# A change to a kernel

A Trainium2 kernel in raw Bass for eight cores. Each change is traced through the code before it is run; then its result is given, and at the end why.

## The inputs

From the reference program:

~~~python
kernel_name = 'mk_vit_tower_cls_d1_tok_img4096_r4_7762e8'
~~~

The reference program's inputs, by name, type and shape, before any split over the cores:

~~~text
x: float32 [32, 128, 64, 2]
cls_tok: float32 [1, 1, 1024]
L0_tok_log_dt: float32 [128, 2]
L0_tok_Lambda: float32 [64, 2]
L0_attn_wq: float32 [1024, 1024]
L0_attn_wk: float32 [256, 1024]
L0_attn_wv: float32 [256, 1024]
L0_attn_wo: float32 [1024, 1024]
L0_ffn_bases: int8 [4, 1024, 1024]
L0_ffn_alphas: float32 [4, 1024, 1]
~~~

## The kernel

This version passes the check below. Parts that the changes do not touch are left out, as marked.

~~~python
import math
from contextlib import ExitStack
import numpy as np
import concourse.bass as bass
from concourse import mybir
F32 = mybir.dt.float32
F32R = mybir.dt.float32r
BF16 = mybir.dt.bfloat16
ALU = mybir.AluOpType
ACT = mybir.ActivationFunctionType
AX = mybir.AxisListType
P = 128
NCORES = 8
BATCH = 32
NB = BATCH // NCORES
T = 128
H = T
D = 1024
NS = 64
IC = D // P
HD = 32
GROUPS = 4
KVW = 256
ROWS = NB * T
NA, NC, ND = 16, 8, 8
NBT = NC * ND
EPS_TOK = 1e-7
EPS_LN = 1e-5
TWO_PI = 2.0 * math.pi
MAGIC = 1.5 * 2.0**23
TURN = 6.283185
FAR = 1.0e30
ROOT_SCALE = HD ** -0.25
K = 4
OB = P // K
NPARTS = 3
PW = 256
RING = 4
PANELS = 14
V_PANEL, K_PANEL, Q_PANEL, O_PANEL, F_PANEL = 0, 1, 2, 6, 10
HC = 8
STEPS = H // HC
XK = 3
QUARTER = STEPS // 4
CW = 32
def host_constants(core):
# ... lines 47 to 50 left out
    exps = np.tile(e.astype(np.float32), (P, 1))
# ... lines 52 to 58 left out
    c["delta"] = np.tile(np.eye(OB, dtype=np.float32), (K, 1))
# ... lines 60 to 64 left out
    cos, sin = ROOT_SCALE * np.cos(emb).T, ROOT_SCALE * np.sin(emb).T
    sin = np.concatenate([-sin[: HD // 2], sin[HD // 2:]])
    c["rope"] = np.concatenate([np.tile(cos, (4, 1)), np.tile(sin, (4, 1))], axis=1).astype(np.float32)
    return c
def need(engine, semaphore, value):
    if value > 0:
        engine.wait_ge(semaphore, value)
def quarter_columns(t, blocks, quarter):
    return t[:, blocks, :].rearrange("p i (b q h) -> p i b q h", b=NB, q=4)[:, :, :, quarter, :]
def load_rows(sp, mem, io, steps, dst, loaded):
    for k in range(XK):
        sp.wait_ge(mem["tok_stored"][k], 16 * len(range(k, steps.stop, XK)))
    first, count = steps.start % QUARTER * HC * NB, len(steps) * HC * NB
    src = io["x_tok"][steps.start * HC:steps.stop * HC].rearrange("h b n -> (h b) n")
    sp.dma_start(dst[first:first + count, :], src).then_inc(loaded, 16)
def prelude(nc, mem, io, block, scope):
    CHUNKS = D // P
    PER = P // OB
    NBASE = 4
    DEEP = 3
    LATE = 6
    START = (0, 2 * QUARTER - 1, 3 * QUARTER - 1)
    SQUARE, NORM, RSTD = 1, 2, 5
    TURN_AFTER = (8, 11, STEPS - 1)
    HIGH_AFTER = (8, 12, STEPS - 1)
    LOW_AFTER = 11
    after = lambda i, lag: [t for t, first in enumerate(START) if min(first + lag, STEPS - 1) == i]
    before = lambda i, lag: [t for t, first in enumerate(START) if min(first + lag, STEPS) == i]
    PANEL_AFTER = (0, 1)
    SPLIT_AFTER = (9, 5)
    SECOND_LOW_AFTER = 9
    CHUNK_AFTER = {2: LATE, 5: LATE + 1}
    STORE_AFTER = {1: 2, 6: 3}
    ROWS_AFTER = {4: 0, 9: 1, 12: 2}
    A_QUARTERS = {1: 1, 4: 2, 7: 3}
    with ExitStack() as ctx:
        sb = lambda n, s, d=F32: ctx.enter_context(nc.sbuf_tensor(n, s, d))
        sem = lambda n: scope.enter_context(nc.semaphore(n))
        NE = ND + NC + NA
        NSMALL = 2 + NE + 11
# ... lines 105 to 114 left out
        SZ = {"D": H * ND, "C": H * NC, "A": H * NA}
        OFF = {"D": 0, "C": H * ND, "A": H * (ND + NC)}
# ... lines 117 to 131 left out
        inv = early(1, 11 * H, H)
        w1, w2 = early(1, 12 * H, H * NB), early(0, 0, H * NB)
        ut = early(0, H * NB, H * NB)
        m = sb("m", [P, 2, 2, H])
        cr = sb("cr", [P, 2, H])
        cp = sb("cp", [P, 2, H])
        U2 = sb("U2", [P, H * NB])
        work = sb("work", [P, 4 * DEEP, HC * NBT])
        B1, B2, G, G2 = ([work[:, DEEP * k + i, :] for i in range(DEEP)] for k in range(4))
        whole = work[:].rearrange("p k n -> p (k n)")
        PAIRS = HC // 2
        xk = [(mem["last_tokens"] if i == (STEPS - 1) % XK else sb(f"xk{i}", [P, PAIRS * NBT]))[:, 0:PAIRS * NBT]
              for i in range(XK)]
        NBLK = D // OB
# ... lines 146 to 161 left out
        pW = [ctx.enter_context(nc.psum_tensor(f"pW{i}", [P, IC, P], F32)) for i in range(2)]
# ... lines 163 to 165 left out
        pD = ctx.enter_context(nc.psum_tensor("pD", [P, H * ND], F32))
        pU = ctx.enter_context(nc.psum_tensor("pU", [P, 512], F32))
        pG = ctx.enter_context(nc.psum_tensor("pG", [P, 512], F32))
# ... lines 169 to 227 left out
        def tile_parts(t, half):
            i = slice(4 * half, 4 * half + 4)
            if t == 0:
                return mem["ch"][:, i, :], mem["cl"][:, i, :], pX[half][:, 0:4 * CW].rearrange("p (i c) -> p i c", i=4)
            return (quarter_columns(mem["th"], i, t - 1), quarter_columns(mem["tl"], i, t - 1),
                    pX[half].rearrange("p (i h b) -> p i b h", i=4, b=NB))
        tile_rows = lambda t: slice(0, CW) if t == 0 else slice(0, P)
        grid = lambda v, ne: v.rearrange("p (h e) -> p h e", e=ne)
        E0 = {"D": 0, "C": ND, "A": ND + NC}
        NEXP = {"D": ND, "C": NC, "A": NA}
# ... lines 238 to 240 left out
        A_CUTS = 4
        a_cut = lambda t, k: t[:, SZ["A"] // A_CUTS * k:SZ["A"] // A_CUTS * (k + 1)]
        def outer(v, n):
            e0, ne = E0[n], NEXP[n]
            return (v.unsqueeze(2).broadcast_to([P, H, ne]),
                    eshift[:, e0:e0 + ne].unsqueeze(1).broadcast_to([P, H, ne]))
        cut = lambda t, i, n: grid(t[:, i * HC * n:(i + 1) * HC * n], n)
        def b_product(C, Dd, i):
            return (cut(C, i, NC).unsqueeze(3).broadcast_to([P, HC, NC, ND]),
                    cut(Dd, i, ND).unsqueeze(2).broadcast_to([P, HC, NC, ND]))
        def g_product(U, A, i):
            return (cut(U, i, NB).unsqueeze(3).broadcast_to([P, HC, NB, NA]),
                    cut(A, i, NA).unsqueeze(2).broadcast_to([P, HC, NB, NA]))
        b_view = lambda t: t.rearrange("p (h c d) -> p h c d", h=HC, c=NC)
        g_view = lambda t: t.rearrange("p (h c a) -> p h c a", h=HC, c=NB)
        @block.sync
        def _(sp):
# ... lines 258 to 264 left out
            def store_weights(p):
                sp.wait_ge(wf_copied, 2 * p + 2)
                sp.dma_start(io["wf"][p], wfs[p % 2][:]).then_inc(wf_stored[p % 2], 16)
            store_weights(0)
            store_weights(1)
            for name in ("ident", "mask", "rope"):
                sp.dma_start(mem[name][:], io[name]).then_inc(mem["const_loaded"], 16)
            sp.dma_start(mem["xc"][:], io["cls"].partition_broadcast(P)).then_inc(mem["xc_loaded"], 16)
            def load_quarter(q):
                steps = range(QUARTER * q, QUARTER * (q + 1))
                if q < 2:
                    sp.wait_ge(wf_stored[q % 2], 32)
                    load_rows(sp, mem, io, steps, rows[q + 1], rows_loaded[q])
                else:
                    sp.wait_ge(turned, 2)
                    load_rows(sp, mem, io, steps if q == 2 else steps[:-1], mem["xn"][q - 2], mem["rows_loaded"][q - 2])
# ... lines 281 to 293 left out
        def _(pool):
            G_ = nc.gpsimd
            def load_bases(c):
                need(pool, wf_ready, c - NBASE + 1)
                pool.dma_start(base[c % NBASE][:], io["bases"][:, PER * c:PER * (c + 1)]).then_inc(
                    base_loaded[c % NBASE], 16)
# ... lines 300 to 304 left out
            def make_pick(chunks):
                cols = slice(NPARTS * PER * chunks.start, NPARTS * PER * chunks.stop)
                shape = [P, cols.stop - cols.start, OB]
                G_.tensor_tensor(pick[:, cols], deltab[:].unsqueeze(1).broadcast_to(shape),
                                 v[:, cols].unsqueeze(2).broadcast_to(shape), ALU.mult).then_inc(pick_ready, 1)
            pool.wait_ge(parts_ready, 1)
            make_pick(range(0, 2))
# ... lines 312 to 326 left out
            def scale_a2(quarter):
                v = a_cut(A2, quarter)
                G_.tensor_tensor(v, v, a_cut(mpart("A"), quarter), ALU.mult).then_inc(a2_scaled, 1)
# ... lines 330 to 333 left out
            def norm_parts(i):
                for t in before(i, RSTD):
                    r = tile_rows(t)
                    pool.wait_ge(var_ready, t + 1)
                    G_.tensor_tensor(rstd[r], var[r], mem["minus_half"][r], ALU.pow).then_inc(rstd_ready, 1)
# ... lines 339 to 361 left out
            def magnitudes(name):
                for e in range(NEXP[name]):
                    last = nc.scalar.activation(grid(mpart(name), NEXP[name])[:, :, e], a[:, 0, :], ACT.Exp,
                                                scale=eshift[:, E0[name] + e:E0[name] + e + 1])
                last.then_inc(mag_ready, 1)
            def copy_weights(n):
                p = n // 2
                act.wait_ge(wf_ready, n + 1)
                if n % 2 == 0:
                    need(act, wf_stored[p % 2], 16 * (p // 2))
                nc.scalar.activation(wfs[p % 2][:, :, P * (n % 2):P * (n % 2) + P], pW[min(n, LATE) % 2 if n < LATE else 1][:],
                                     ACT.Copy).then_inc(wf_copied, 1)
# ... lines 374 to 404 left out
            def high_parts(t):
                for half in range(2):
                    act.wait_ge(turned, 2 * t + half + 1)
                    high, _, source = tile_parts(t, half)
                    nc.scalar.activation(high, source, ACT.Copy).then_inc(high_ready, 1)
# ... lines 410 to 455 left out
        def _(dve):
            n = [0]
            def link(ins):
                n[0] += 1
                ins.then_inc(chain, 1)
                dve.wait_ge(chain, n[0])
            V = nc.vector
            dve.wait_ge(loaded, 32)
            V.tensor_tensor(lam2[:, 0:1], lam[:, 0:1], lam[:, 0:1], ALU.mult)
            link(V.tensor_tensor(lam2[:, 1:2], lam[:, 1:2], lam[:, 1:2], ALU.mult))
            V.tensor_tensor(lam2[:, 0:1], lam2[:, 0:1], lam2[:, 1:2], ALU.add)
            dve.wait_ge(dt_ready, 1)
            link(V.tensor_scalar(g[:, 0:1], lam[:, 0:1], 0.0, None, ALU.is_gt))
            for i in range(2):
                V.tensor_scalar(a[:, i, :], dt[:, i, :], lam[:, i:i + 1], None, ALU.mult)
            link(V.tensor_scalar(g[:, 4:5], g[:, 0:1], -2.0, 1.0, ALU.mult, ALU.add))
            link(V.tensor_scalar(z[:, 0], a[:], g[:, 4:5], None, ALU.mult))
            V.tensor_scalar(z[:, 1], z[:, 0], float(D), None, ALU.mult).then_inc(z_ready, 1)
# ... lines 474 to 476 left out
            for k, name in enumerate("DCA"):
                e = slice(E0[name], E0[name] + NEXP[name])
                last = V.tensor_scalar(eshift[:, e], exps[:, e], g[:, k + 1:k + 2], None, ALU.add)
            last.then_inc(a_ready, 1)
            dve.wait_ge(alpha_loaded, 32)
# ... lines 482 to 493 left out
            link(V.tensor_tensor(grid(pD[:], ND), *outer(turns_p, "D"), ALU.mult))
            link(V.tensor_scalar(k_d, pD[:], MAGIC, MAGIC, ALU.add, ALU.subtract))
            V.tensor_tensor(D2, pD[:], k_d, ALU.subtract).then_inc(d_phase, 1)
            dve.wait_ge(z_ready, 1)
            yv = pU[:].rearrange("p (s r h) -> p s r h", s=2, r=2)
            V.tensor_scalar(yv[:, 0], z[:, :, 1, :], 1.0 / TWO_PI, None, ALU.mult)
            link(V.tensor_scalar(yv[:, 1], z[:, :, 1, :], 0.5 / TWO_PI, None, ALU.mult))
            link(V.tensor_scalar(k_y, pU[:], MAGIC, MAGIC, ALU.add, ALU.subtract))
            V.tensor_tensor(phase_y[:], pU[:], k_y, ALU.subtract).then_inc(y_phase, 1)
            dve.wait_ge(a_phase, 1)
            V.tensor_scalar(whole[:, 0:SZ["A"]], A2, MAGIC, MAGIC, ALU.add, ALU.subtract).then_inc(a_round, 1)
            f_c = part("C")
            link(V.tensor_tensor(grid(f_c, NC), *outer(turns_p, "C"), ALU.mult))
            halves = [f_c[:, 512 * k:512 * k + 512] for k in range(2)]
            V.tensor_scalar(pU[:], halves[0], MAGIC, MAGIC, ALU.add, ALU.subtract)
            link(V.tensor_scalar(pG[:], halves[1], MAGIC, MAGIC, ALU.add, ALU.subtract))
            V.tensor_tensor(halves[0], halves[0], pU[:], ALU.subtract)
            link(V.tensor_tensor(halves[1], halves[1], pG[:], ALU.subtract))
# ... lines 512 to 516 left out
            dve.wait_ge(tanh2_ready, 2)
            V.tensor_scalar(ps, tanh, 1.0, None, ALU.add)
            link(V.tensor_scalar(qs, tanh, -1.0, 1.0, ALU.mult, ALU.add))
            dve.wait_ge(half2_ready, 1)
            link(V.tensor_tensor(ws, half2, ps, ALU.mult))
# ... lines 522 to 527 left out
            V.scalar_tensor_tensor(vs[:, 0], m[:, 0, 1], lam[:, 0:1], xs[:, 0], ALU.mult, ALU.subtract)
            V.scalar_tensor_tensor(vs[:, 1], m[:, 0, 1], lam[:, 1:2], xs[:, 1], ALU.mult, ALU.add)
            u_den = ps[:, 1]
            link(V.tensor_scalar(u_den, tanh2, -1.0, 1.0, ALU.mult, ALU.add))
            link(V.tensor_tensor(u_den, half2[:, 1], u_den, ALU.mult))
            link(V.tensor_tensor(u_den, u_den, tanh2, ALU.add))
            link(V.scalar_tensor_tensor(den, u_den, lam2[:, 0:1], root2, ALU.mult, ALU.add))
            link(V.tensor_tensor(ps[:, 0], den, qs[:, 0], ALU.mult))
            link(V.reciprocal(inv, ps[:, 0]))
            V.tensor_tensor(qs[:, 1], inv, qs[:, 1], ALU.mult)
            V.tensor_tensor(xs, m[:, :, 0], vs[:, 0:1].broadcast_to([P, 2, H]), ALU.mult)
            link(V.tensor_tensor(cr[:], m[:, :, 0], vs[:, 1:2].broadcast_to([P, 2, H]), ALU.mult))
            V.tensor_tensor(cp[:, 0], xs[:, 0], cr[:, 1], ALU.add)
            link(V.tensor_tensor(cp[:, 1], xs[:, 1], cr[:, 0], ALU.subtract))
            F = ws
            link(V.tensor_tensor(F, cp[:], qs[:, 1:2].broadcast_to([P, 2, H]), ALU.mult))
            per_image = lambda t: t.unsqueeze(2).broadcast_to([P, H, NB])
            wv = lambda t: grid(t, NB)
            dve.wait_ge(w_loaded, 48)
            V.scalar_tensor_tensor(wv(pU[:]), per_image(F[:, 1]), signs[:, 8:9], wv(w1), ALU.mult, ALU.mult)
# ... lines 548 to 558 left out
            def scale_a1(quarter):
                v = a_cut(A1[:], quarter)
                V.tensor_tensor(v, v, a_cut(mpart("A"), quarter), ALU.mult).then_inc(a1_scaled, 1)
            dve.wait_ge(a_sin, 1)
            scale_a1(0)
            def low_parts(t):
                for half in range(2):
                    dve.wait_ge(high_ready, 2 * t + half + 1)
                    high, low, source = tile_parts(t, half)
                    V.tensor_tensor(low, source, high.bitcast(F32), ALU.subtract).then_inc(low_ready, 1)
            for i in range(STEPS):
# ... lines 570 to 586 left out
                dve.wait_ge(g2_ready, i + 1)
                V.tensor_tensor(G[u], pG[:], G2[u], ALU.add).then_inc(g_ready, 1)
            low_parts(1)
            mem["low_of_last_rows"] = lambda: low_parts(2)
        @block.tensor
        def _(pe):
            def weights(n):
                pe.wait_ge(pick_ready, 1 if n < 2 else 2)
                pe.wait_ge(base_loaded[n % NBASE], 16 * (n // NBASE + 1))
                need(pe, wf_copied, n - 1 if n < LATE else n)
                for b in range(PER):
                    for i in range(IC):
                        for k in range(NPARTS):
                            last = nc.tensor.matmul(pW[n % 2 if n < LATE else 1][:, i, OB * b:OB * (b + 1)],
                                                    base[n % NBASE][:, b, P * i:P * (i + 1)],
                                                    pick[:, NPARTS * (PER * n + b) + k, :],
                                                    start=(k == 0), stop=(k == NPARTS - 1))
                last.then_inc(wf_ready, 1)
# ... lines 605 to 607 left out
            for i in range(STEPS):
# ... lines 609 to 613 left out
                for q in range(PAIRS):
                    for k, b in enumerate((B1, B2)):
                        for r in range(2):
                            h = 2 * q + r
                            last = nc.tensor.matmul(pK[i % 2][64 * r:64 * r + NB * NA, q * NBT:(q + 1) * NBT],
                                                    G[u][:, h * NB * NA:(h + 1) * NB * NA],
                                                    b[u][:, h * NBT:(h + 1) * NBT], start=(k == 0), stop=(k == 1))
                last.then_inc(multiplied, 1)
# ... lines 622 to 638 left out
UNIT = [(0, 0), (1, 0), (2, 0), (0, 1), (1, 1), (2, 1), (3, 0), (3, 1)]
UNITS = len(UNIT)
FIRST_UNITS = 3
KEY_PARTS = (slice(0, 2), slice(2, 4))
CLS = NB
VECTOR_SPLITS = range(F_PANEL - 1)
STATS = {"ns": "n", "ms": "m"}
ITEMS = ("x", "cv", "cvt", "ck", "ckt", "v", "k", "q", "o", "oc", "y", "f", "fc")
def schedule():
# ... lines 648 to 670 left out
    for u in range(UNITS + 1):
        for j in range(4):
            quarter = 4 * u + j - 1
            exponentials = [("ex", quarter // 4, quarter % 4)] if 0 <= quarter < 4 * UNITS else []
            if u < FIRST_UNITS or (u == FIRST_UNITS and j == 0):
                exponentials = [("ex", u, k) for k in first_exponentials[u, j]]
            turns = [("t", u - 1, j)] if u >= 1 else []
# ... lines 678 to 681 left out
            else:
                if u < UNITS:
                    s += {0: [("sc", u, 0), ("sc", u, 1)], 1: [], 2: [("sc", u, 3)], 3: []}[j]
                s += exponentials + turns if j == 0 else turns + (exponentials if j < 3 else [])
            if u >= 2 and j == 0:
                s += [("pv", u - 2)]
            if u >= 2 and j == 1:
                s += [("am", u - 2)]
            if u >= 1 and j == 1:
                s += [("on", u - 1), ("rb", u - 1)]
            if FIRST_UNITS <= u < UNITS and j == 1:
                s += [("sc", u, 2)]
            if u >= 2 and j == 1 + late:
                s += [("al", u - 2)]
            if u >= 2 and j == 2 + late:
                s += [("tl", u - 2)]
            if u >= 1 and j == 3:
                s += [("a", u - 1), ("ac", u - 1)]
            if j == 3:
                s += exponentials
            s += fill.get((u, j), [])
    last = UNITS - 1
    s += [("pv", last), ("m", 2)] + o(3, 0, 1) + [("am", last), ("al", last)] + o(3, 0, 2) + [("tl", last)]
    s += y(2)[:1] + o(3, 0, 3) + y(2)[1:]
    s += o(3, 1, 0) + [("split", 11), ("low", 11)] + o(3, 1, 1) + o(3, 1, 2) + o(3, 1, 3) + [("ms", 3)]
    s += [("f", 0, 0), ("m", 3), ("split", 12), ("f", 0, 1), ("low", 12), ("f", 0, 2), ("y", 3, 0), ("split", 13), ("f", 1, 0), ("y", 3, 1)]
    s += [("f", 1, 1), ("low", 13), ("fc",), ("f", 0, 3), ("f", 1, 2), ("f", 1, 3)]
    s += [("f", p, b) for p in range(2, 4) for b in range(NB)]
    return s
def banks_of(seq):
    attention = range(seq.index(("v", 0)), len(seq) - [step[0] for step in seq][::-1].index("pv"))
    bank, before, latest, turn = {}, {}, {}, 0
    for i, step in enumerate(seq):
        if step[0] in ITEMS:
            if step[0] == "k":
                bank[step], before[step] = 4 + step[1], None
                continue
            turn = (turn + 1) % (2 if i in attention else 4)
            bank[step], before[step] = turn, latest.get(turn)
            latest[turn] = step
    return bank, before
def place_of(panel):
    if panel < RING or panel == F_PANEL:
        return min(panel, RING)
    place = panel % RING if panel < F_PANEL else (panel - 1) % RING
    return {0: 1, 1: 0}.get(place, place)
def panel_of(step):
    kind = step[0]
    first = {"cv": V_PANEL, "v": V_PANEL, "ck": K_PANEL, "k": K_PANEL, "q": Q_PANEL, "o": O_PANEL, "f": F_PANEL, "fc": F_PANEL}
    if kind not in first:
        return None
    return first[kind] + (step[1] // 2 if kind == "q" else step[1] if kind in ("o", "f") else 0)
def transformer(nc, mem, io, block):
    SEQ = schedule()
    ITEM = {}
    for step in SEQ:
        if step[0] in ITEMS:
            ITEM[step] = len(ITEM)
    LAST_USE = {}
    for step, number in ITEM.items():
        if panel_of(step) is not None:
            LAST_USE[panel_of(step)] = number
    BANK, BEFORE = banks_of(SEQ)
    NORMS = {step: i for i, step in enumerate(s for s in SEQ if s[0] in ("n", "m"))}
    ROPES = {step: i for i, step in enumerate(s for s in SEQ if s[0] in ("k", "q"))}
    HIGHS = {step: i for i, step in enumerate(s for s in SEQ if s[0] in ("x", "al", "y"))}
    with ExitStack() as ctx:
        sb = lambda n, s, d=F32: ctx.enter_context(nc.sbuf_tensor(n, s, d))
        sem = lambda n: ctx.enter_context(nc.semaphore(n))
        stage, panel_loaded = mem["stage"], mem["panel_loaded"]
        wh = [mem[f"w{i}"][:, 0] for i in range(2)] + [sb(f"wh{i}", [P, IC, PW], F32R)[:] for i in range(2, RING)]
        wl = [mem[f"w{i}"][:, 1] for i in range(2)] + [sb(f"wl{i}", [P, IC, PW], F32R)[:] for i in range(2, RING)]
        ident, mask = mem["ident"], mem["mask"]
        rope = mem["rope"][:].rearrange("p (k t) -> p k t", k=2)
        x = sb("x", [P, NB, D])
        xc = mem["xc"]
        th, tl = mem["th"], mem["tl"]
        ctop = sb("ctop", [P, 2, CW])
        ch, cl = mem["ch"], mem["cl"]
        wsum = [sb(f"wsum{i}", [P, 2, PW]) for i in range(2)]
        xn = mem["xn"]
        stats = [sb(f"stats{i}", [P, 2, 6]) for i in range(2)]
        mv = [sb(f"mv{i}", [P, 2]) for i in range(2)]
        rstd = [sb(f"rstd{i}", [P, 1]) for i in range(2)]
        minus_half = mem["minus_half"]
        with ExitStack() as early:
            QT = early.enter_context(nc.sbuf_tensor("QT", [P, IC, ROWS], F32))
        after_queries = sb("after_queries", [P, 2, IC, PW], F32R)
        wh.append(after_queries[:, 0])
        wl.append(after_queries[:, 1])
        KT = sb("KT", [P, 2, ROWS])
        V = sb("V", [P, NB, KVW // HD, HD])
        rs = [sb(f"rs{i}", [P, ROWS]) for i in range(2)]
        TZ = T + 1
        pr = [sb(f"pr{i}", [P, 16 * TZ]) for i in range(2)]
        pt = [sb(f"pt{j}", [P, 4 * T]) for j in range(4)]
        ob = sb("ob", [P, 4 * T])
        top = [sb(f"top{i}", [P, 16]) for i in range(2)]
        sums = [sb(f"sums{i}", [P, 16]) for i in range(2)]
        ecls = [sb(f"ecls{i}", [P, 16]) for i in range(2)]
        rec = [sb(f"rec{i}", [P, 16]) for i in range(2)]
        kcls = sb("kcls", [P, 2])
        vcol = sb("vcol", [P, 2])
        vrow, krow = mem["last_tokens"][:, 0:KVW], mem["last_tokens"][:, KVW:2 * KVW]
        recb = mem["last_tokens"][:, 0:4 * T]
        pI = [ctx.enter_context(nc.psum_tensor(f"pI{i}", [P, ROWS], F32)) for i in range(2)]
        pS = [ctx.enter_context(nc.psum_tensor(f"pS{j}", [P, 4 * T], F32)) for j in range(4)]
        pT = ctx.enter_context(nc.psum_tensor("pT", [P, 4 * T], F32))
        pO = ctx.enter_context(nc.psum_tensor("pO", [P, 4 * T], F32))
        pR = pO
        item_banks = pI + pS
# ... lines 793 to 798 left out
        item_ready = sem("item_ready")
        item_taken = sem("item_taken")
        high_ready = sem("high_ready")
        cls_value = sem("cls_value")
# ... lines 803 to 805 left out
        key_ready = sem("key_ready")
        sin_done = sem("sin_done")
        roped = sem("roped")
        scored = sem("scored")
        masked = sem("masked")
# ... lines 811 to 823 left out
        stored = sem("stored")
        rotated = lambda step: (QT if step[0] == "q" else KT)[:, step[1], :]
        tile_cols = lambda b: slice(T * b, T * (b + 1))
        panel_cols = lambda p: slice(PW * p, PW * (p + 1))
        four = lambda bank: bank[:].rearrange("p (i t) -> p i t", i=4)
        def parts_of(step):
            kind = step[0]
            if kind == "al":
                b, kb = UNIT[step[1]]
                return [t[:, 4 * kb:4 * kb + 4, tile_cols(b)] for t in (th, tl)]
            blocks = slice(4 * step[2], 4 * step[2] + 4)
            if step[1] == CLS and kind == "y":
                return [t[:, blocks, :] for t in (ch, cl)]
            if kind == "x":
                return [quarter_columns(t, blocks, step[1]) for t in (th, tl)]
            return [t[:, blocks, tile_cols(step[1])] for t in (th, tl)]
        def source_of(step):
            if step[0] == "al":
                return four(ob)
            bank = item_banks[BANK[step]]
            if step[0] == "y" and step[1] == CLS:
                return bank[:, 0:4 * CW].rearrange("p (i t) -> p i t", i=4)
            if step[0] == "x":
                return bank[:].rearrange("p (i h b) -> p i b h", i=4, b=NB)
            return four(bank)
        with_zero = lambda t, j: t[:, 4 * TZ * j:4 * TZ * (j + 1)].rearrange("p (m k) -> p m k", m=4)
# ... lines 850 to 852 left out
        def _(sp):
            load_rows(sp, mem, io, range(STEPS - 1, STEPS), xn[1], mem["rows_loaded"][1])
            for n in range(2, PANELS):
# ... lines 856 to 859 left out
                if n == K_PANEL + 3:
                    for b in range(NB):
                        sp.dma_start(x[:, b, :], io["x_tok"][:, b, :]).then_inc(x_loaded, 16)
            stores = 0
            for step in SEQ:
                if step[0] == "f":
                    sp.wait_ge(item_taken, ITEM[step] + 1)
                    _, p, b = step
                    sp.dma_start(io["out"][b, :, panel_cols(p)], x[:, b, panel_cols(p)]).then_inc(stored, 16)
                    stores += 1
                elif step[0] == "fc":
                    sp.wait_ge(item_taken, ITEM[step] + 1)
                    sp.dma_start(io["out_cls"], xc[0:CW, 0:P]).then_inc(stored, 16)
                    stores += 1
            sp.wait_ge(stored, 16 * stores)
        def norm_rows(kind, tile):
            return slice(0, CW) if (kind, tile) == ("m", CLS) else slice(0, P)
        @block.gpsimd
        def _(pool):
# ... lines 879 to 882 left out
            for t in pr:
                nc.gpsimd.memset(t[:].rearrange("p (n k) -> p n k", k=TZ)[:, :, T:TZ], 0.0).then_inc(zeros_ready, 1)
            for step in SEQ:
                kind = step[0]
                if kind in STATS:
                    i = NORMS[STATS[kind], step[1]]
                    rows = norm_rows(STATS[kind], step[1])
                    pool.wait_ge(var_ready, i + 1)
                    nc.gpsimd.tensor_tensor(rstd[i % 2][rows, :], mv[i % 2][rows, 1:2], minus_half[rows, :],
                                            ALU.pow).then_inc(rstd_ready, 1)
                if kind == "low" and step[1] not in VECTOR_SPLITS:
                    n = step[1]
                    pool.wait_ge(split_high, n + 1)
                    if n - 1 in VECTOR_SPLITS:
                        pool.wait_ge(split_low, n)
                    for k in range(4):
                        c = slice(IC * PW // 4 * k, IC * PW // 4 * (k + 1))
                        last = nc.gpsimd.tensor_tensor(wl[place_of(n)].rearrange("p i n -> p (i n)")[:, c], stage[n % 2][:, c],
                                                       wh[place_of(n)].rearrange("p i n -> p (i n)")[:, c].bitcast(F32),
                                                       ALU.subtract)
                    last.then_inc(split_low, 1)
                elif kind == "sums":
                    n = step[1]
                    pool.wait_ge(panel_loaded[n % 2], 16 * (n // 2 + 1))
                    if n - O_PANEL >= 2:
                        pool.wait_ge(item_ready, ITEM["oc", n - O_PANEL - 2] + 1)
                    out = wsum[n % 2][:]
                    of_head = stage[n % 2][:].rearrange("p (k m n) -> p k m n", k=2, m=GROUPS)
                    for m in range(1, GROUPS):
                        done = sum_ready if m == GROUPS - 1 else sum_chain
                        if m > 1:
                            pool.wait_ge(sum_chain, (GROUPS - 2) * (n - O_PANEL) + m - 1)
                        nc.gpsimd.tensor_tensor(out, of_head[:, :, 0] if m == 1 else out, of_head[:, :, m],
                                                ALU.add).then_inc(done, 1)
                elif kind == "rb":
                    u = step[1]
                    pool.wait_ge(on_done, u + 1)
                    if u >= 1:
                        pool.wait_ge(spread_turned, u)
                    else:
                        pool.wait_ge(item_taken, ITEM["v", NB - 1] + 1)
                        pool.wait_ge(item_ready, ITEM["ckt",] + 1)
                    nc.gpsimd.tensor_copy(recb.rearrange("p (m j d) -> p m j d", m=4, j=4),
                                          rec[u % 2][:].rearrange("p (j m) -> p m j", m=4).unsqueeze(3)
                                          .broadcast_to([P, 4, 4, HD])).then_inc(spread, 1)
                elif kind in ("k", "q"):
                    r = ROPES[step]
                    if kind == "q":
                        pool.wait_ge(item_taken, ITEM[step] + 1)
                    else:
                        pool.wait_ge(key_ready, step[1] + 1)
                    both = lambda ap: ap.rearrange("p (b t) -> p b t", t=T)
                    sin = rope[:, 1:2, :].broadcast_to([P, NB, T])
                    nc.gpsimd.tensor_tensor(both(rs[r % 2][:]), both(rs[r % 2][:]), sin, ALU.mult).then_inc(sin_done, 1)
                    pool.wait_ge(sin_done, r + 1)
                    out = rotated(step)
                    nc.gpsimd.tensor_tensor(out, out, rs[r % 2][:],
                                            ALU.add if kind == "q" else ALU.subtract).then_inc(roped, 1)
        @block.scalar
        def _(act):
            for step in SEQ:
                kind = step[0]
                if kind == "split":
                    n = step[1]
                    act.wait_ge(panel_loaded[n % 2], 16 * (n // 2 + 1))
                    earlier = [k for k in range(n) if place_of(k) == place_of(n)]
                    if earlier:
                        act.wait_ge(item_ready, LAST_USE[earlier[-1]] + 1)
                    if n == F_PANEL:
                        act.wait_ge(scored, 4 * UNITS)
                    nc.scalar.activation(wh[place_of(n)].rearrange("p i n -> p (i n)"), stage[n % 2][:],
                                         ACT.Copy).then_inc(split_high, 1)
                elif kind in ("x", "y"):
                    act.wait_ge(item_ready, ITEM[step] + 1)
                    nc.scalar.activation(parts_of(step)[0], source_of(step), ACT.Copy).then_inc(high_ready, 1)
                elif kind == "ac":
                    u = step[1]
                    act.wait_ge(spread_turned, u + 1)
                    need(act, attended, u)
                    nc.scalar.activation(ob[:], pR[:], ACT.Copy).then_inc(spread_copied, 1)
                elif kind == "al":
                    kb = UNIT[step[1]][1]
                    act.wait_ge(divided, step[1] + 1)
                    if step[1] == 0:
                        act.wait_ge(item_ready, ITEM["q", 2 * GROUPS - 1] + 1)
                    nc.scalar.activation(parts_of(step)[0], source_of(step), ACT.Identity,
                                         bias=vcol[:, kb:kb + 1]).then_inc(high_ready, 1)
                elif kind == "ex":
                    _, u, j = step
                    par = u % 2
                    act.wait_ge(top_ready, 4 * u + j + 1)
# ... lines 974 to 989 left out
        def _(dve):
            V_ = nc.vector
            n = [0]
            def link(ins):
                n[0] += 1
                ins.then_inc(chain, 1)
                dve.wait_ge(chain, n[0])
            def statistics(step):
                kind, tile = STATS[step[0]], step[1]
                i = NORMS[kind, tile]
                src = xn[tile - 2] if kind == "n" else xc if tile == CLS else x[:, tile]
                rows = norm_rows(kind, tile)
                if kind == "n":
                    dve.wait_ge(mem["rows_loaded"][tile - 2], 16 if tile == 2 else 32)
                    if tile == 2:
                        dve.wait_ge(mem["tokens_multiplied"], T // HC)
                else:
                    dve.wait_ge(item_taken, ITEM[("oc", 3) if tile == CLS else ("o", 3, tile, 1)] + 1)
                for h in range(2):
                    last = V_.bn_stats(stats[i % 2][rows, h, :], src[rows, 512 * h:512 * h + 512])
                link(last)
                need(dve, xn_ready, i - 1)
                link(V_.bn_aggr(mv[i % 2][rows, :], stats[i % 2][rows]))
                V_.tensor_scalar(mv[i % 2][rows, 1:2], mv[i % 2][rows, 1:2], EPS_LN, None, ALU.add).then_inc(var_ready, 1)
            def norm(step):
                kind, tile = step
                i = NORMS[step]
                src = xn[tile - 2] if kind == "n" else xc if tile == CLS else x[:, tile]
                rows = norm_rows(kind, tile)
                earlier = [s for s, k in NORMS.items() if k == i - 2]
                if earlier:
                    dve.wait_ge(item_ready, ITEM[("x" if earlier[0][0] == "n" else "y", earlier[0][1], 1)] + 1)
                dve.wait_ge(rstd_ready, i + 1)
                V_.tensor_scalar(xn[i % 2][rows, :], src[rows], mv[i % 2][rows, 0:1], rstd[i % 2][rows, :], ALU.subtract,
                                 ALU.mult).then_inc(xn_ready, 1)
            def rotary(step):
                r, number = ROPES[step], ITEM[step]
                src = item_banks[BANK[step]]
                need(dve, roped, r - 1)
                both = lambda ap: ap.rearrange("p (b t) -> p b t", t=T)
                cos = rope[:, 0:1, :].broadcast_to([P, NB, T])
                V_.tensor_tensor(both(rotated(step)), both(src[:]), cos, ALU.mult)
                V_.stream_shuffle(rs[r % 2][:], src[:], [(i + HD // 2) % HD for i in range(HD)]).then_inc(item_taken, 1)
                if step[0] == "k":
                    dve.wait_ge(item_taken, number + 1)
                    V_.tensor_scalar(rotated(step), rotated(step), kcls[:, step[1]:step[1] + 1], -1.0,
                                     ALU.subtract, ALU.mult).then_inc(key_ready, 1)
            for step in SEQ:
                kind = step[0]
                number = ITEM.get(step)
                bank = item_banks[BANK[step]] if number is not None else None
                if kind in STATS:
                    statistics(step)
                    if step == ("ns", 2):
                        mem["low_of_last_rows"]()
                elif kind in ("n", "m"):
                    norm(step)
                elif kind == "low" and step[1] in VECTOR_SPLITS:
                    panel = step[1]
                    dve.wait_ge(split_high, panel + 1)
                    if panel == 2:
                        dve.wait_ge(split_low, 2)
                    if panel - 1 not in VECTOR_SPLITS:
                        dve.wait_ge(split_low, panel)
                    V_.tensor_tensor(wl[place_of(panel)].rearrange("p i n -> p (i n)"), stage[panel % 2][:],
                                     wh[place_of(panel)].rearrange("p i n -> p (i n)").bitcast(F32),
                                     ALU.subtract).then_inc(split_low, 1)
                elif kind in ("x", "y", "tl"):
                    if kind == "tl":
                        step = ("al", step[1])
                    dve.wait_ge(high_ready, HIGHS[step] + 1)
                    hi, lo = parts_of(step)
                    src = source_of(step)
                    if kind == "tl":
                        kb = UNIT[step[1]][1]
                        V_.scalar_tensor_tensor(lo, src, vcol[:, kb:kb + 1], hi.bitcast(F32), ALU.add,
                                                ALU.subtract).then_inc(attended, 1)
                    else:
                        V_.tensor_tensor(lo, src, hi.bitcast(F32), ALU.subtract).then_inc(item_taken, 1)
                elif kind == "sc":
                    _, u, j = step
                    par = u % 2
                    dve.wait_ge(scored, 4 * u + j + 1)
                    if u >= 2:
                        dve.wait_ge(pt_ready, 4 * (u - 2) + j + 1)
                    v = quarter_of(pr[par], j)
                    V_.tensor_tensor(v, four(pS[j]), mask[:].unsqueeze(1).broadcast_to([P, 4, T]),
                                     ALU.add).then_inc(masked, 1)
                    dve.wait_ge(masked, 4 * u + j + 1)
                    dve.wait_ge(zeros_ready, 2)
                    V_.tensor_reduce(tops(top[par], j), with_zero(pr[par], j), AX.X, ALU.min).then_inc(top_ready, 1)
                elif kind == "on":
                    u = step[1]
                    par = u % 2
                    dve.wait_ge(ecls_ready, u + 1)
                    dve.wait_ge(exped, 4 * u + 4)
                    link(V_.tensor_tensor(ecls[par][:], sums[par][:], ecls[par][:], ALU.add))
                    need(dve, spread, u - 1)
                    V_.reciprocal(rec[par][:], ecls[par][:]).then_inc(on_done, 1)
                elif kind == "am":
                    dve.wait_ge(spread_copied, step[1] + 1)
                    dve.wait_ge(pv_done, step[1] + 1)
                    V_.tensor_tensor(ob[:], pO[:], ob[:], ALU.mult).then_inc(divided, 1)
                elif number is not None:
                    dve.wait_ge(item_ready, number + 1)
                    if kind in ("cv", "ck"):
                        dve.wait_ge(mem["tok_stored"][(STEPS - 1) % XK], 16 * len(range((STEPS - 1) % XK, STEPS, XK)))
                        V_.tensor_copy((vrow if kind == "cv" else krow)[:], bank[:, 0:KVW]).then_inc(item_taken, 1)
                    elif kind in ("cvt", "ckt"):
                        src = bank[:, 0:2 * P].rearrange("p (k t) -> p k t", k=2)[:, :, 0]
                        if kind == "ckt":
                            V_.tensor_scalar(kcls[:], src, ROOT_SCALE, None, ALU.mult).then_inc(item_taken, 1)
                        else:
                            V_.tensor_copy(vcol[:], src).then_inc(item_taken, 1)
                            dve.wait_ge(item_taken, number + 1)
                            V_.tensor_copy(ctop[:], vcol[:].unsqueeze(2).broadcast_to([P, 2, CW])).then_inc(cls_value, 1)
                    elif kind == "v":
                        dve.wait_ge(item_taken, ITEM["cv",] + 1)
                        by_head = lambda t: t.rearrange("p (h d) -> p h d", d=HD)
                        V_.tensor_tensor(V[:, step[1], :, 0:HD], by_head(bank[:, 0:KVW]), by_head(vrow[:]),
                                         ALU.subtract).then_inc(item_taken, 1)
                    elif kind in ("k", "q"):
                        rotary(step)
                    elif kind in ("o", "f"):
                        p, b = step[1:3]
                        res = x[:, b, panel_cols(p)]
                        if kind == "o":
                            dve.wait_ge(x_loaded, 16 * NB)
                        V_.tensor_tensor(res, bank[:, 0:PW], res, ALU.add).then_inc(item_taken, 1)
                    else:
                        width = PW if kind == "oc" else P
                        c0 = PW * step[1] if kind == "oc" else 0
                        res = xc[0:CW, c0:c0 + width]
                        V_.tensor_tensor(res, bank[0:CW, 0:width], res, ALU.add).then_inc(item_taken, 1)
        @block.tensor
        def _(pe):
            pe.wait_ge(const_loaded, 48)
            def three(out, lhs, rhs, blocks=range(IC)):
                for i in blocks:
                    for k, (a, b) in enumerate(((0, 0), (0, 1), (1, 0))):
                        last = nc.tensor.matmul(out, lhs(a, i), rhs(b, i), start=(i == blocks.start and k == 0),
                                                stop=(i == blocks.stop - 1 and k == 2))
                return last
            X = (th, tl)
            C = (ch, cl)
            def key_part(block, quarters):
                W = (wh[place_of(K_PANEL)], wl[place_of(K_PANEL)])
                out = item_banks[BANK["k", block]][:].rearrange("p (b q h) -> p b q h", b=NB, q=4)[:, :, quarters, :]
                rows = [t[:].rearrange("p i (b q h) -> p i b q h", b=NB, q=4)[:, :, :, quarters, :] for t in X]
                c = slice(P * block, P * block + P)
                return three(out, lambda k, i: W[k][:, i, c], lambda k, i: rows[k][:, i])
            def item(step):
                kind, number = step[0], ITEM[step]
                bank = item_banks[BANK[step]]
                if BEFORE[step] is not None:
                    pe.wait_ge(item_taken, ITEM[BEFORE[step]] + 1)
                panel = panel_of(step)
                if panel is not None:
# ... lines 1148 to 1151 left out
                    W = (wh[place_of(panel)], wl[place_of(panel)])
                if kind in ("x", "y"):
                    _, tile, half = step
                    norm = ("n" if kind == "x" else "m", tile)
                    pe.wait_ge(xn_ready, NORMS[norm] + 1)
                    rows = CW if kind == "y" and tile == CLS else P
                    for i in range(4):
                        c = (4 * half + i) * P
                        last = nc.tensor.transpose(bank[:, i * rows:(i + 1) * rows],
                                                   xn[NORMS[norm] % 2][0:rows, c:c + P], ident[0:rows, 0:rows])
                elif kind in ("cv", "ck"):
                    if kind == "ck":
                        pe.wait_ge(mem["early_low"], 2)
                        pe.wait_ge(mem["tokens_evicted"], STEPS)
                    last = three(bank[:, 0:KVW], lambda k, i: C[k][:, i, 0:1].broadcast_to([P, P]), lambda k, i: W[k][:, i, :])
                elif kind in ("cvt", "ckt"):
                    pe.wait_ge(item_taken, ITEM[kind[:2],] + 1)
                    row = vrow if kind == "cvt" else krow
                    for kb in range(2):
                        last = nc.tensor.transpose(bank[:, P * kb:P * (kb + 1)], row[:, P * kb:P * (kb + 1)], ident[:])
                elif kind == "v":
                    pe.wait_ge(item_taken, ITEM["x", 3, 1] + 1)
                    last = three(bank[:, 0:KVW], lambda k, i: X[k][:, i, tile_cols(step[1])], lambda k, i: W[k][:, i, :])
                elif kind == "k":
# ... lines 1176 to 1179 left out
                elif kind in ("o", "f"):
# ... lines 1181 to 1184 left out
                    else:
                        pe.wait_ge(item_taken, ITEM["y", b, 1] + 1)
                    last = three(bank[:, 0:PW], lambda k, i: X[k][:, i, tile_cols(b)], lambda k, i: W[k][:, i, :], blocks)
                elif kind == "oc":
# ... lines 1189 to 1193 left out
                else:
                    pe.wait_ge(item_taken, ITEM["y", CLS, 1] + 1)
                    last = three(bank[0:CW, 0:P], lambda k, i: C[k][:, i, :], lambda k, i: W[k][:, i, 0:P])
                last.then_inc(item_ready, 1)
            for step in SEQ:
# ... lines 1199 to 1205 left out
                elif kind == "sc":
# ... lines 1207 to 1209 left out
                    b, kb = UNIT[u]
                    pe.wait_ge(roped, ROPES["q", 4 * kb + 3] + 1)
                    need(pe, masked, 4 * u)
                    for m in range(4):
# ... lines 1214 to 1243 left out
def build(nc, io):
    with ExitStack() as ctx:
        io["x_tok"] = nc.dram_tensor("x_tok", [H, NB, D], F32, kind="Internal").ap()
        io["wf"] = nc.dram_tensor("wf", [D // PW, P, IC, PW], F32, kind="Internal").ap()
        mem = {"stage": [ctx.enter_context(nc.sbuf_tensor(f"stage{i}", [P, IC * PW], F32)) for i in range(2)],
               "panel_loaded": [ctx.enter_context(nc.semaphore(f"panel_loaded{i}")) for i in range(2)]}
        for name, shape in (("xc", [P, D]), ("ident", [P, P]), ("mask", [P, T]), ("rope", [P, 2 * T]), ("minus_half", [P, 1])):
            mem[name] = ctx.enter_context(nc.sbuf_tensor(name, shape, F32))
        with ExitStack() as early:
            mem["mag"] = early.enter_context(nc.sbuf_tensor("mag", [P, 2 * IC * PW], F32))
            mem["base"] = [early.enter_context(nc.sbuf_tensor(f"base{i}", [P, IC * ROWS], BF16)) for i in range(4)]
        for name, shape in (("w0", [P, 2, IC, PW]), ("th", [P, IC, ROWS]), ("tl", [P, IC, ROWS]), ("w1", [P, 2, IC, PW]),
                            ("ch", [P, IC, CW]), ("cl", [P, IC, CW])):
            mem[name] = ctx.enter_context(nc.sbuf_tensor(name, shape, F32R))
        mem["last_tokens"] = ctx.enter_context(nc.sbuf_tensor("last_tokens", [P, HC * NBT], F32))
        mem["xn"] = [ctx.enter_context(nc.sbuf_tensor(f"xn{i}", [P, D], F32)) for i in range(2)]
        for name in ("const_loaded", "xc_loaded", "split_high", "split_low"):
            mem[name] = ctx.enter_context(nc.semaphore(name))
        mem["tok_stored"] = [ctx.enter_context(nc.semaphore(f"tok_stored{i}")) for i in range(XK)]
        mem["rows_loaded"] = [ctx.enter_context(nc.semaphore(f"rows_loaded{i}")) for i in range(2)]
# ... lines 1264 to 1266 left out
def kernel(x, cls_tok, L0_tok_log_dt, L0_tok_Lambda, L0_attn_wq, L0_attn_wk, L0_attn_wv, L0_attn_wo,
# ... lines 1268 to 1279 left out
    for c in range(NCORES):
        bases = turn(turn(f(L0_ffn_bases), c, 1), c, 2)
        alphas = turn(f(L0_ffn_alphas), c, 1)
        arrays = {
            "W": lay(f(x)[NB * c:NB * (c + 1)].transpose(3, 2, 1, 0)).reshape(P, H * NB),
            "log_dt": lay(f(L0_tok_log_dt).T),
            "cls": lay(turn(f(cls_tok).reshape(D), c, 0)),
# ... lines 1287 to 1291 left out
        arrays["small"] = lay(np.concatenate([np.tile(f(L0_tok_Lambda), (2, 1)), arrays["small"]], axis=1))
# ... lines 1293 to 1295 left out
    for name, a in cores[0].items():
        io[name] = nc.dram_tensor("in_" + name, a.shape, mybir.dt.from_np(a.dtype), kind="ExternalInput").ap()
    io["out"] = nc.dram_tensor("out_tokens", (NB, T, D), F32, kind="ExternalOutput").ap()
    io["out_cls"] = nc.dram_tensor("out_cls", (CW, P), F32, kind="ExternalOutput").ap()
# ... lines 1300 to 1307 left out
~~~

## The check

Each version is built for the chip and then run in the instruction-level simulator with its race detector on. The run must end, and the outputs must be finite and agree with the reference within bounds. A version can fail by a data race, a semaphore race, a deadlock, NaN or inf, wrong values, a read of memory that it has not written, or a refusal by the build. The simulator fills memory that was never written with NaN and refuses most reads of bytes that still belong to an earlier tile.

## Change 1, to the kernel above

~~~diff
--- before.py
+++ after.py
@@ -744,6 +744,7 @@
     BANK, BEFORE = banks_of(SEQ)
     NORMS = {step: i for i, step in enumerate(s for s in SEQ if s[0] in ("n", "m"))}
     ROPES = {step: i for i, step in enumerate(s for s in SEQ if s[0] in ("k", "q"))}
+    LAST_ROPE = list(ROPES)[-1]
     HIGHS = {step: i for i, step in enumerate(s for s in SEQ if s[0] in ("x", "al", "y"))}
     with ExitStack() as ctx:
         sb = lambda n, s, d=F32: ctx.enter_context(nc.sbuf_tensor(n, s, d))
@@ -925,7 +926,7 @@
                     nc.gpsimd.tensor_copy(recb.rearrange("p (m j d) -> p m j d", m=4, j=4),
                                           rec[u % 2][:].rearrange("p (j m) -> p m j", m=4).unsqueeze(3)
                                           .broadcast_to([P, 4, 4, HD])).then_inc(spread, 1)
-                elif kind in ("k", "q"):
+                elif kind in ("k", "q") and step != LAST_ROPE:
                     r = ROPES[step]
                     if kind == "q":
                         pool.wait_ge(item_taken, ITEM[step] + 1)
@@ -1034,6 +1035,13 @@
                     dve.wait_ge(item_taken, number + 1)
                     V_.tensor_scalar(rotated(step), rotated(step), kcls[:, step[1]:step[1] + 1], -1.0,
                                      ALU.subtract, ALU.mult).then_inc(key_ready, 1)
+                if step == LAST_ROPE:
+                    dve.wait_ge(item_taken, number + 1)
+                    sin = rope[:, 1:2, :].broadcast_to([P, NB, T])
+                    V_.tensor_tensor(both(rs[r % 2][:]), both(rs[r % 2][:]), sin, ALU.mult).then_inc(sin_done, 1)
+                    dve.wait_ge(sin_done, r + 1)
+                    dve.wait_ge(roped, r)
+                    V_.tensor_tensor(rotated(step), rotated(step), rs[r % 2][:], ALU.add).then_inc(roped, 1)
             for step in SEQ:
                 kind = step[0]
                 number = ITEM.get(step)
~~~

### Trace

1. The diff, hunk by hunk.
 - `LAST_ROPE = list(ROPES)[-1]`: a Python name for the last "k"/"q" step in `SEQ`.
 - Pool: the rope branch skips that step, so its waits, both tensor_tensor ops and its `sin_done` and `roped` increments leave Pool.
 - DVE: the end of `rotary` gains the two ops on `rs[r % 2]`, `rope` and `rotated(step)`, with waits on `item_taken`, `sin_done` and `roped`.

2. Which step is last? `ITEM["q", 2 * GROUPS - 1]` and `ROPES["q", 4 * kb + 3]` give q indices 0..7, and there are two keys, so `ROPES` numbers 0..9 and the last has r = 9. Scoring the kb = 0 units waits only for q 3, so a q of the second group comes last. The ADD of the new code matches Pool's `ALU.add if kind == "q"`.

3. Are the operands legal? `rs`, `rope` and `QT` are SBUF float32 starting at partition 0. The VectorE page of the Trainium skill asks that two SBUF inputs start in the same quadrant, and these do. `rope` was loaded under `const_loaded`. Pool's earlier rotations read it, and DVE's own `cos` read in `rotary` covers the same tensor, so no new unwritten byte is touched.

4. Same-engine hazards on DVE. `stream_shuffle(rs[1], ...)` increments `item_taken`. The new code waits `item_taken >= number + 1` before the multiply reads `rs[1]`, as the Trainium skill's DRAIN warning on the VectorE page requires. The multiply increments `sin_done` and the add waits `sin_done >= 10`. The cos product precedes the shuffle on DVE's in-order queue. These reads are covered.

5. `roped`. Pool increments it for r = 0..8, reaching 9. DVE waits `roped >= 9`, then adds and makes it 10. PE's kb = 1 wait is `roped >= 10`, so all ten are needed and the final increment follows Pool's. Earlier waits of at most 9 are met by Pool alone. This semaphore is sound.

6. `sin_done`. For each rope, Pool runs the multiply with `.then_inc(sin_done, 1)`, then `wait_ge(sin_done, r + 1)`, then the add.
 - First trip, r = 0: the increment makes 1 and the wait is for 1. Only Pool counts.
 - Middle trip, r = 4: 5 and 5. DVE's increment is far off.
 - r = 8 on Pool: its increment should make 9, and its wait is for 9.
 - r = 9 on DVE: the increment should make 10, and the wait is for 10.

7. Can DVE's increment arrive before Pool's for r = 8? Ahead of its multiply DVE has `need(dve, roped, r - 1)`, that is `roped >= 8`, which proves only ropes 0..7 and `sin_done = 8`. `item_taken >= number + 1` is counted by DVE itself. `dve.wait_ge(roped, r)`, the line that proves rope 8 done, stands after the multiply and its increment. So with `sin_done` at 8, DVE can raise it to 9 while Pool's multiply for r = 8 is queued or running. Pool's `wait_ge(sin_done, 9)` is then met by the wrong increment, and its add may read `rs[0]` before the sine product has landed. The GPSIMD page of the Trainium skill says consecutive Pool instructions are no barrier between the cores, which is why a private counter mattered.

8. Does another path order rope 8 before DVE's multiply? The `item_ready` wait for the last q leads to PE, whose bank wait is on `item_taken`, counted by DVE, not on `roped`. Pool's `rb` follows in program order and raises `spread`; PE's turn or DVE's `am` could carry that back if such a step stands between the last two q steps. The positions are set by `fill` in the omitted lines of `schedule`. Printed `on(u)` needs only `spread >= u - 1`, which lags. Nothing printed supplies the edge.

9. Deadlock? DVE waits on Pool's rope 8, which needs `item_taken` of an earlier step. Pool's work before it depends on earlier `SEQ` steps, so no cycle appears.

10. Buffers. `rs[1]` was last used by rope 7, covered by `roped >= 8`. `rs[0]`, still in use by rope 8, is not touched by the new multiply. No direct memory conflict arises apart from the one that follows from the wrong count.

11. Weighing: the operands, `roped` and the data addresses hold. The weak point is `sin_done`, now counted by two engines with the ordering wait one instruction too late. The forecast is a semaphore race at Pool's wait for 9, unless the unseen step order puts a closing chain between the last two query steps.

Verdict before the run: it fails with a semaphore race (chance of passing: 25 in 100).

### Result

The version failed with a semaphore race.

~~~text
SemaphoreRace: DVE (I-2569) increments semaphore 184:sin_done from 9 to 10 and is not ordered after Pool (I-1929)'s wait for it >= 9, which can be met by Pool (I-1927) (incremented it to 9) and also by this update: on hardware the wait may pass after either.
~~~

## Trying a fix

Step 7 found this: DVE (I-2569) is its early multiply, Pool (I-1929) the wait for rope 8 on `sin_done`. The repair puts `dve.wait_ge(roped, r)` ahead of that multiply; `roped` at 9 follows Pool's wait. No other printed place has the slip.

~~~diff
--- before.py
+++ after.py
@@ -1037,9 +1037,9 @@
                                      ALU.subtract, ALU.mult).then_inc(key_ready, 1)
                 if step == LAST_ROPE:
+                    dve.wait_ge(roped, r)
                     dve.wait_ge(item_taken, number + 1)
                     sin = rope[:, 1:2, :].broadcast_to([P, NB, T])
                     V_.tensor_tensor(both(rs[r % 2][:]), both(rs[r % 2][:]), sin, ALU.mult).then_inc(sin_done, 1)
                     dve.wait_ge(sin_done, r + 1)
-                    dve.wait_ge(roped, r)
                     V_.tensor_tensor(rotated(step), rotated(step), rs[r % 2][:], ALU.add).then_inc(roped, 1)
             for step in SEQ:
~~~

Only Pool can bring `roped` to 9, and it does so after its wait for `sin_done` at 9, so DVE's increment to 10 is ordered after that wait. The add keeps its order, since the moved wait still precedes it. The new risk is a stall of DVE before the multiply, but Pool's rope 8 needs only earlier steps, and DVE already waited there for it before the add. A second hidden fault looks unlikely. Chance of passing: 93 in 100.

The patched version passed the check.

The run confirms that `dve.wait_ge(roped, r)` ahead of the multiply closes the race and brings no deadlock; the patched version was not run on a chip. The patch cures the fault and keeps the last rope on DVE. It gives up the overlap of DVE's sine multiply with Pool's rope 8. A private semaphore for DVE's multiply could keep that overlap, but was not run. The added line and the removed line were tested together.

## Why change 1 failed

The rule behind the message: an increment that can meet a wait for at least a count, and is ordered neither after that wait nor after the increments it counted, is a race. Before the change Pool alone raised `sin_done`, and its program order put each increment after its previous wait.

On a chip the early increment could let Pool's add read `rs[0]` before the sine product has landed. The GPSIMD page says a Pool instruction is not held back by the previous one's completion, and a core may still be writing, so the wait carries real weight. With the same partition range each core reads its own share, and the page's measured stale read concerns a different core's partitions; whether this add would read stale is not run.

The trace in hindsight. The forecast was right, and step 7 decided it. The result settles step 8's doubt: no path through `spread` or the omitted `fill` order supplied the edge. Step 8 rested on left-out lines of `schedule` and said so. Step 2's "a q of the second group comes last" also rested on unseen order. Step 7 used the between-cores warning for two operations on the same partitions, a looser fit than it suggests. The pass of the patched version agrees with steps 5 and 9: `roped` is sound, and waiting for rope 8 closes no cycle.

To carry over. When part of a Pool loop that counts a private semaphore moves to another engine, check that the new engine's increment is ordered after the old engine's last wait on that count, or after the increments which that wait counts. The wait that gives this order must stand before the increment, not merely before the final use.
